# A change to a kernel

A Trainium2 kernel in raw Bass. Each change is traced through the code before it is run; then its result is given, and at the end why.

## The inputs

The reference program's inputs, by name, type and shape:

~~~text
x: float32 [2048, 256]
adj: int32 [2048, 2048]
L0_gnn_x2: float32 [2048, 256]
L0_gnn_v: float32 [2048, 256]
L1_gnn_in_W: float32 [256, 256]
L1_gnn_in_b: float32 [256]
L1_gnn_out_W: float32 [256, 256]
L1_gnn_out_b: float32 [256]
L1_gnn_r_W: float32 [256, 768]
L1_gnn_r_b: float32 [256]
L1_gnn_z_W: float32 [256, 768]
L1_gnn_z_b: float32 [256]
L1_gnn_h_W: float32 [256, 768]
L1_gnn_h_b: float32 [256]
L1_gnn_o1_W: float32 [256, 256]
L1_gnn_o1_b: float32 [256]
L1_gnn_o2_W: float32 [256, 256]
L1_gnn_o2_b: float32 [256]
L2_gnn_W_self: float32 [256, 256]
L2_gnn_b_self: float32 [256]
L2_gnn_W_nb: float32 [256, 256]
L2_gnn_b_nb: float32 [256]
L2_gnn_W_comb: float32 [512, 256]
L2_gnn_b_comb: float32 [256]
L3_gnn_WQ: float32 [256, 256]
L3_gnn_WK: float32 [256, 256]
L3_gnn_WV: float32 [256, 256]
L3_gnn_we: float32 [1, 32]
L3_gnn_be: float32 [1]
~~~

## The kernel

This version passes the check below. Parts that the changes do not touch are left out, as marked.

~~~python
from contextlib import ExitStack
import concourse.bass as bass
from concourse import mybir
ALU = mybir.AluOpType
ACT = mybir.ActivationFunctionType
F32 = mybir.dt.float32
F16 = mybir.dt.float16
BF16 = mybir.dt.bfloat16
I32 = mybir.dt.int32
AX_X = mybir.AxisListType.X
P = 128
N = 2048
D = 256
H = 8
HD = D // H
NT = N // P
DC = D // P
CW = 512
NC = N // CW
# ... lines 20 to 24 left out
def split_halves(nc, eng, hi, lo, src, scale, hi_done):
    nc.vector.tensor_scalar(hi, src, scale, None, ALU.mult).then_inc(hi_done[0], 1)
    hi_done[1] += 1
    eng.wait_ge(hi_done[0], hi_done[1])
    return nc.vector.scalar_tensor_tensor(lo, src, scale, hi, ALU.mult, ALU.subtract)
HG = P // HD
def stack_head(queue, h, stack, hi, lo, order, done):
    fc, r = divmod(h, HG)
    for g, half in enumerate(order):
        queue.dma_start(stack[g * HD:(g + 1) * HD, h, :],
                        (hi, lo)[half][r * HD:(r + 1) * HD, fc, :]).then_inc(done, 16)
    return 16 * len(order)
# ... lines 37 to 43 stand in the diff
    LAST = PAIRS - 1
    TW = 1024 if hard else 512
    TC = N // TW
    SC = 2
    SW = N // SC
    NB = 4
    CREDIT = 2 * SC * H
    BANKS = [0, 1] if hard else [0, 1, 2, 0, 1, 2, 0, 2]
    EARLY = 2 if hard else 3
    OB = 2 if hard else 1
    low = -2.0 ** 60 if hard else -BIG
    PT = F16 if hard else F32
    with ExitStack() as ctx:
        def sb(n, shape, dt):
            return ctx.enter_context(nc.sbuf_tensor(name + n, shape, dt))
        def sem(n):
            return ctx.enter_context(nc.semaphore(name + n))
        mask = sb("mask", [P, 2, N], F32)
        S = sb("S", [P, NB, N], F32)
        pt_hi = sb("pt_hi", [P, 2, N], F16)
        pt_lo = None if hard else sb("pt_lo", [P, 2, N], F16)
        mn = sb("mn", [P, NB, SC], F32)
        sums = sb("sums", [P, 2, H], F32)
        rinv = sb("rinv", [P, 2, H], F32)
# ... lines 68 to 74 stand in the diff
        adj_landed = [sem(f"adj_landed{b}") for b in range(2)]
        adj_used = sem("adj_used")
        scores_ready = sem("scores_ready")
        masked = sem("masked")
        probs_ready = sem("probs_ready")
        transposed = sem("transposed")
# ... lines 81 to 92 stand in the diff
        x_landed = sem("x_landed") if x_rows is not None else None
        beside_landed = sem("beside_landed") if beside else None
        passed_dve = sem("passed_dve")
        passed_pool = sem("passed_pool")
# ... lines 97 to 100 left out
        def bank(b, c):
            n = (TC * b + c) % len(BANKS)
            back = next(d for d in range(1, len(BANKS) + 1) if BANKS[(n - d) % len(BANKS)] == BANKS[n])
            return BANKS[n], back
        def bank_free(pe, i, j, c):
            u, b = spot(i, j)[:2]
            back = bank(b, c)[1]
            if hard:
                pe.wait_ge(half_read[c], u + 1)
                return
            units, user = divmod(c - back, TC)
            if user == TC - 1:
                pe.wait_ge(last_used, 2 + u + units + 1)
            else:
                pe.wait_ge(banks_used, (TC - 1) * (2 + u + units) + user + 1)
# ... lines 116 to 129 left out
        def _(sp):
            if stacks:
                for h in range(1, H):
                    for stack in stacks:
                        stack_head(sp, h, *stack, stack_landed[h - 1])
            if x_rows is not None:
                for landed in stack_landed:
                    sp.wait_ge(landed, 16 * 4 * len(stacks))
                sp.dma_start(X[:], x_rows).then_inc(x_landed, 16)
                for dst, src in beside:
                    sp.dma_start(dst, src).then_inc(beside_landed, 16)
            with sp.Fori(1, PAIRS) as i:
                for b in range(2):
                    sp.wait_ge(adj_used, 2 * i + b - 1)
                    sp.dma_start(adj_in[:, b, :],
                                 adj_tiles[bass.ds(2 * i + b, 1)].rearrange("o p n -> (o p) n")
                                 ).then_inc(adj_landed[b], 16)
            if beside:
# ... lines 148 to 157 stand in the diff
                        pool.wait_ge(adj_landed[b], 16 * i)
                    pool.wait_ge(masked, CREDIT + SC * H * (2 * i + b - 1))
                    pool.sem_inc(passed_pool, 1)
                    nc.gpsimd.tensor_scalar(mask[:, b, :], adj_in[:, b, :], 0.0, low, ALU.is_le, ALU.mult
                                            ).then_inc(unbiased, 1)
                    pool.wait_ge(unbiased, 2 * i + b + 1)
                    pool.sem_inc(passed_pool, 1)
                    nc.gpsimd.tensor_scalar(mask[:, b, :], mask[:, b, :], score_bias, None, ALU.add
                                            ).then_inc(adj_used, 1)
                pool.wait_ge(first_mask, 1)
                pool.sem_inc(adj_used, 1)
                make_mask(0, 1)
                with pool.Fori(1, PAIRS) as i:
                    for b in range(2):
                        make_mask(i, b)
# ... lines 173 to 181 stand in the diff
                    u, b, h, q = spot(i, j)
                    at = (j // H + 1) % 2
                    cols = slice(h * MW, (h + 1) * MW)
                    if h == 0:
# ... lines 186 to 190 left out
                        pool.sem_inc(passed_pool, 1)
                    part = nc.gpsimd.tensor_scalar(mask[:, at, cols], adj_in[:, at, cols], 0.0, low, ALU.is_le,
                                                   ALU.mult)
                    if h == PARTS - 1:
# ... lines 195 to 201 stand in the diff
                pool.wait_ge(first_mask, 1)
                pool.sem_inc(adj_used, 1)
                pair(0, False)
# ... lines 205 to 208 left out
        def _(pe):
            def scores(i, j, chunks):
                u, b, h, q = spot(i, j)
                if stacks and 0 < j < H and chunks[0] == 0 and (not isinstance(i, int) or i == 0):
                    pe.wait_ge(stack_landed[h - 1], 16 * 4 * len(stacks))
                for c in chunks:
                    pe.wait_ge(masked, CREDIT - SC + SC * u + c + 1)
                    for k in range(SW // CW):
                        col = c * SW + k * CW
                        last = nc.tensor.matmul(ps_S[:, c, k * CW:(k + 1) * CW],
                                                qs[:, h, bass.ds(q * P, P)] if not isinstance(q, int)
                                                else qs[:, h, q * P:(q + 1) * P],
                                                ks[:, h, col:col + CW], start=True, stop=True)
                    last.then_inc(scores_ready, 1)
            def flip(i, j, c):
                u, b, h, q = spot(i, j)
                src = hot[:, b % NB, :] if hard else S[:, b % NB, :]
                at, back = bank(b, c)
                pe.wait_ge(probs_ready, (NB if hard else 0) + u + 1)
                bank_free(pe, i, j, c)
                for k in range(TW // P):
                    last = nc.tensor.transpose(ps_T[:, at, k * P:(k + 1) * P],
                                               src[:, c * TW + k * P:c * TW + (k + 1) * P], ident[:])
                last.then_inc(transposed, 1)
            def weigh(i, j):
                u, b, h, q = spot(i, j)
                if hard:
                    for c in range(TC):
                        pe.wait_ge(half_read[c], u + 2)
                else:
                    pe.wait_ge(banks_used, (TC - 1) * (2 + u + 1))
# ... lines 240 to 242 left out
                halves = [pt_hi] if hard else [pt_hi, pt_lo]
                for t in range(NT):
                    for half in halves:
                        last = nc.tensor.matmul(ps_O[:, (j // H) % OB, h, :], half[:, b % 2, t * P:(t + 1) * P],
                                                vs[:, t, h, :], start=(t == 0 and half is pt_hi),
                                                stop=(t == NT - 1 and half is halves[-1]))
                last.then_inc(pv_done, 1)
            def slot(i, j):
# ... lines 251 to 257 left out
                if valid(i, j):
                    for c in range(EARLY, TC):
                        flip(i, j, c)
                if valid(i, j + 3):
                    scores(i, j + 3, [0])
# ... lines 263 to 269 stand in the diff
            run(pe, prologue, slot)
        @block.scalar
        def _(act):
            def exponent(i, j):
                u, b, h, q = spot(i, j)
                at = b % NB
                act.wait_ge(masked, CREDIT + SC * (u + 1))
                if hard:
                    act.wait_ge(transposed, TC * (u + 1))
                    nc.scalar.activation(hot[:, at, :], S[:, at, :], ACT.Exp, bias=mn[:, at, 1:2],
# ... lines 280 to 283 left out
            def high(i, j, c):
                u, b, h, q = spot(i, j)
                act.wait_ge(transposed, NB * TC + TC * u + c + 1)
                if c == 0:
                    act.wait_ge(pv_done, u + 1)
                nc.scalar.activation(pt_hi[:, b % 2, c * TW:(c + 1) * TW], ps_T[:, bank(b, c)[0], :], ACT.Copy
# ... lines 290 to 295 stand in the diff
            def low_out(i, j):
                u, b, h, q = spot(i, j)
                act.wait_ge(pv_done, 2 + u + 1)
                nc.scalar.activation(o_low[:, (j // H) % 2, :, :], ps_O[:, (j // H) % OB, :, HD:2 * HD], ACT.Copy
                                     ).then_inc(olow_ready, 1)
            def slot(i, j):
                if not hard and valid(i, j):
                    for c in range(TC - 1):
                        high(i, j, c)
# ... lines 305 to 312 stand in the diff
            def prologue():
                if hard:
                    act.sem_inc(half_read[0], 1)
                    act.sem_inc(probs_ready, NB)
                else:
                    act.sem_inc(last_used, 2)
# ... lines 319 to 321 left out
        def _(dve):
            def mask_chunk(i, j, c):
# ... lines 324 to 326 left out
                if c == 0:
                    if hard:
                        dve.wait_ge(probs_ready, u + 1)
                    else:
                        dve.wait_ge(transposed, TC * (u + 1))
# ... lines 332 to 334 left out
                dve.sem_inc(passed_dve, 1)
                cols = slice(c * SW, (c + 1) * SW)
                nc.vector.tensor_tensor_reduce(S[:, b % NB, cols], ps_S[:, c, :], mask[:, (j // H) % 2, cols], -scale,
                                               mn[:, b % NB, 0:1] if c else -scale * low / 2 if hard else 3.0e38,
                                               ALU.add, ALU.min, accum_out=mn[:, b % NB, c:c + 1]).then_inc(masked, 1)
            def take_half(i, j):
                u, b, h, q = spot(i, j)
                dve.wait_ge(transposed, NB * TC + TC * (u + 1))
                dve.wait_ge(pv_done, u + 1)
                nc.vector.tensor_copy(pt_hi[:, b % 2, TW:2 * TW], ps_T[:, bank(b, 1)[0], :]).then_inc(half_read[1], 1)
# ... lines 345 to 351 stand in the diff
                u, b, h, q = spot(i, j)
                at = (j // H) % 2
                dve.wait_ge(olow_ready, q + 1)
                nc.vector.tensor_tensor(o_sum[:, at], ps_O[:, (j // H) % OB, :, 0:HD], o_low[:, at], ALU.add
                                        ).then_inc(o_used, 1)
                if not hard:
                    nc.vector.reciprocal(rinv[:, at, :], sums[:, at, :]).then_inc(tail, 1)
            def normalise(i, j):
# ... lines 360 to 363 left out
                nc.vector.tensor_tensor(o_sum[:, at], o_sum[:, at],
                                        rinv[:, at, :].rearrange("p (h o) -> p h o", o=1).broadcast_to([P, H, HD]),
                                        ALU.mult).then_inc(tail, 1)
            def add_to_x(i, j):
                u, b, h, q = spot(i, j)
                at = (j // H) % 2
                if hard:
# ... lines 371 to 373 left out
                if x_rows is not None:
                    dve.wait_ge(x_landed, 16)
                xq = X[:, q, :] if isinstance(q, int) else X[:, bass.ds(q, 1), :].rearrange("p o d -> p (o d)")
                nc.vector.scalar_tensor_tensor(xq, o_sum[:, at].rearrange("p h d -> p (h d)"), out_scale, xq,
                                               ALU.mult, ALU.add)
            def slot(i, j):
# ... lines 380 to 384 left out
                if not hard and valid(i, j):
                    low_half(i, j, 0)
                    low_half(i, j, 1)
                if hard and valid(i, j):
                    take_half(i, j)
                if ending and not hard:
# ... lines 391 to 393 left out
                if not hard and valid(i, j):
# ... lines 395 to 397 left out
            def prologue():
                dve.sem_inc(masked, CREDIT)
                if hard:
                    dve.sem_inc(half_read[1], 1)
                else:
                    dve.sem_inc(banks_used, 2 * (TC - 1))
                dve.sem_inc(o_used, OB)
                first = nc.vector.tensor_scalar(mask[:, 0, :], adj_in[:, 0, :], 0.0, low, ALU.is_le, ALU.mult)
                if hard:
                    first.then_inc(unbiased, 1)
                    dve.wait_ge(unbiased, 1)
                    first = nc.vector.tensor_scalar(mask[:, 0, :], mask[:, 0, :], score_bias, None, ALU.add)
                first.then_inc(first_mask, 1)
                dve.wait_ge(first_mask, 1)
                for j in range(2):
# ... lines 413 to 419 stand in the diff
        def sb(n, shape, dt):
            return ctx.enter_context(nc.sbuf_tensor(name + n, shape, dt))
        def sem(n):
            return ctx.enter_context(nc.semaphore(name + n))
# ... lines 424 to 428 left out
        if update is not None:
            jobs, func, bias, YT = update
            ps_y = ctx.enter_context(nc.psum_tensor(name + "ps_y", [P, 4, CW], F32))
            ps_back = ctx.enter_context(nc.psum_tensor(name + "ps_back", [P, 2, 2, D], F32))
# ... lines 433 to 442 left out
        if XT is not None:
            ps = ctx.enter_context(nc.psum_tensor(name + "ps", [P, 2, CW], F32))
            flipped = sem("flipped")
            read = sem("read")
# ... lines 447 to 464 stand in the diff
                for n in range(2 * c, 2 * c + 2):
                    pe.wait_ge(y_ready, DC * (c + 1))
                    if n >= 2:
                        pe.wait_ge(x_updated, n - 1)
                    for k in range(2):
                        t = 2 * n + k
                        for fc in range(DC):
                            last = nc.tensor.transpose(ps_back[:, n % 2, k, fc * P:(fc + 1) * P],
                                                       YT[:, fc, t * P:(t + 1) * P], ident[:])
                    last.then_inc(y_back, 1)
            if update is not None:
                for c in range(NC):
                    for oc in range(DC):
# ... lines 478 to 480 left out
                        for k, (W, src) in enumerate(jobs):
                            for kc in range(DC):
                                last = nc.tensor.matmul(ps_y[:, n % 4, :], W[:, kc, oc * P:(oc + 1) * P],
                                                        src[:, kc, c * CW:(c + 1) * CW], start=(k == 0 and kc == 0),
# ... lines 485 to 489 left out
            if beside is not None:
                beside.products(pe)
            if XT is not None:
                for n, (fc, c) in enumerate(groups):
# ... lines 494 to 496 left out
                    for k in range(CW // P):
                        last = nc.tensor.transpose(ps[:, n % 2, k * P:(k + 1) * P],
                                                   X[:, c * (CW // P) + k, fc * P:(fc + 1) * P], ident[:])
                    last.then_inc(flipped, 1)
        @block.scalar
        def _(act):
            if update is not None:
                for n in range(NC * DC):
                    c, oc = divmod(n, DC)
                    act.wait_ge(y_made, n + 1)
                    nc.scalar.activation(YT[:, oc, c * CW:(c + 1) * CW], ps_y[:, n % 4, :], func,
                                         bias=bias[:, oc:oc + 1], scale=1.0).then_inc(y_ready, 1)
            if beside is not None:
                beside.copy_biases(act)
# ... lines 511 to 513 left out
            if beside is not None:
                beside.copies(act)
            if XT is not None:
                for n, (fc, c) in enumerate(groups):
                    act.wait_ge(flipped, n + 1)
                    nc.scalar.activation(XT[:, fc, c * CW:(c + 1) * CW], ps[:, n % 2, :], ACT.Copy
                                         ).then_inc(read, 1)
        @block.vector
        def _(dve):
            nc.vector.memset(eps[:], EPS).then_inc(eps_done, 1)
            if beside is not None:
                beside.bias_columns(dve)
# ... lines 526 to 529 left out
            for n in range(NT // 2):
                pair = slice(2 * n, 2 * n + 2)
                if update is not None:
                    dve.wait_ge(y_back, n + 1)
                    nc.vector.tensor_tensor(X[:, pair, :], ps_back[:, n % 2], X[:, pair, :], ALU.add
                                            ).then_inc(x_updated, 1)
                    dve.wait_ge(x_updated, n + 1)
                for t in range(2 * n, 2 * n + 2):
                    nc.vector.bn_stats(stats[:, t, :], X[:, t, :]).then_inc(stats_done, 1)
# ... lines 539 to 544 left out
            for t in range(NT):
                nc.vector.tensor_scalar(X[:, t, :], X[:, t, :], mean_var[:, t, 0:1], rstd[:, t:t + 1],
                                        ALU.subtract, ALU.mult).then_inc(normed, 1)
            if halves is not None:
                dve.wait_ge(normed, NT)
                nc.vector.tensor_scalar(halves[:, :, 0, :], X[:, :, :], STATE_SCALE, None, ALU.mult
                                        ).then_inc(hi_done, 1)
                dve.wait_ge(hi_done, 1)
                nc.vector.scalar_tensor_tensor(halves[:, :, 1, :], X[:, :, :], STATE_SCALE, halves[:, :, 0, :],
                                               ALU.mult, ALU.subtract)
            if beside is not None:
                beside.degree_parts(dve)
def gated_loads(ins, G, bload, gate_bias):
    loads = [(bload[:, s, :], ins[f"L1_gnn_{n}_b"]) for s, n in enumerate(("in", "out"))]
    for g, n in enumerate("rzh"):
        loads.append((G[:, :, g, :], ins[n + "WT"].rearrange("(c p) f -> p c f", p=P)))
        loads.append((gate_bias[:, g, :], ins[f"L1_gnn_{n}_b"]))
    return loads
class GatedWeights:
    EACH = GATES * D // 2
    def __init__(self, nc, ctx, ins, G, bload, cparts, sel):
        def sb(n, shape, dt):
            return ctx.enter_context(nc.sbuf_tensor("gw_" + n, shape, dt))
        def sem(n):
            return ctx.enter_context(nc.semaphore("gw_" + n))
        self.nc, self.ins, self.bload, self.cparts, self.sel = nc, ins, bload, cparts, sel
        self.Gflat = G[:].rearrange("p c g f -> p c (g f)")
        self.W = [sb("W0", [P, DC, D], F32), sb("W1", [P, DC, D], F32)]
        self.bcol = sb("bcol", [P, 2, DC, 6], F32)
        self.c_all = sb("c_all", [6, GATES * D], F32)
        self.piece = sb("piece", [6, 3, GATES * D], BF16)
        self.ps = ctx.enter_context(nc.psum_tensor("gw_ps", [P, 2, 2, CW], F32))
        self.psc = ctx.enter_context(nc.psum_tensor("gw_psc", [6, 2, CW], F32))
        self.landed = sem("landed")
# ... lines 579 to 584 left out
    def load(self, sp):
        for s, n in enumerate(("in", "out")):
            sp.dma_start(self.W[s][:], self.ins[f"L1_gnn_{n}_W"].rearrange("(c p) f -> p c f", p=P)
                         ).then_inc(self.landed, 16)
    def products(self, pe):
# ... lines 590 to 598 left out
        pe.wait_ge(self.landed, 16 * 2)
        for n in range(2 * DC):
# ... lines 601 to 603 left out
            for half in range(2):
                for kc in range(DC):
                    last = nc.tensor.matmul(self.ps[:, n % 2, half, 0:EACH], self.W[s][:, kc, fc * P:(fc + 1) * P],
# ... lines 607 to 609 left out
    def copy_biases(self, act):
        act.wait_ge(self.cmade, 1)
        for dst in (self.c_all[:], self.piece[:, 0, :]):
            self.nc.scalar.activation(dst.rearrange("p (a e) -> p a e", a=2), self.psc[:, :, 0:self.EACH], ACT.Copy
# ... lines 614 to 619 left out
    def link(self, dve, ins):
        ins.then_inc(self.chain, 1)
        self.count += 1
        dve.wait_ge(self.chain, self.count)
    def bias_columns(self, dve):
        nc = self.nc
        self.link(dve, nc.vector.memset(self.bcol[:], 0.0))
        for s in range(2):
            b = self.bload[:, s, :].rearrange("p (c o) -> p c o", o=1).broadcast_to([P, DC, 3])
            ins = nc.vector.tensor_copy(self.bcol[:, s, :, 3 * s:3 * s + 3], b)
        self.link(dve, ins)
# ... lines 631 to 640 left out
def soft_inputs(nc, xT, x2T, v, adj, adj_in, ks_stack, qs_stack, vs, in_scale):
    with ExitStack() as ctx:
        def sb(n, shape, dt):
            return ctx.enter_context(nc.sbuf_tensor("si_" + n, shape, dt))
        def sem(n):
            return ctx.enter_context(nc.semaphore("si_" + n))
        raw = [sb(f"raw{n}", [P, DC, N], F32) for n in range(2)]
        raw_v = sb("raw_v", [P, NT * H, HD], F32)
        landed = [[sem(f"landed{n}_{fc}") for fc in range(DC)] for n in range(2)]
# ... lines 650 to 655 left out
        stacks = (ks_stack, qs_stack)
        @block.sync
        def _(sp):
            for fc in range(DC):
                for n, src in enumerate((x2T, xT)):
                    sp.dma_start(raw[n][:, fc, :], src[fc * P:(fc + 1) * P, :]).then_inc(landed[n][fc], 16)
# ... lines 662 to 667 left out
            for b in range(2):
                sp.dma_start(adj_in[:, b, :], adj[b * P:(b + 1) * P, :]).then_inc(adj_landed, 16)
# ... lines 670 to 672 left out
        def _(dve):
            for fc in range(DC):
                for n, (stack, hi, lo, order) in enumerate(stacks):
                    dve.wait_ge(landed[n][fc], 16)
# ... lines 677 to 681 left out
def build_adjacency(nc, adj, stage, A, AT, halves, kept, deg_rows, ident16):
# ... lines 683 to 685 left out
    with ExitStack() as ctx:
# ... lines 687 to 691 left out
        landed = [ctx.enter_context(nc.semaphore(f"ba_landed{b}")) for b in range(2)]
# ... lines 693 to 701 left out
        def _(sp):
            for t in range(NT):
                if t >= 2:
                    sp.wait_ge(cast, t - 1)
                sp.dma_start(stage[:, t % 2, :], adj_tiles[t]).then_inc(landed[t % 2], 16)
        @block.scalar
        def _(act):
            for t in range(NT):
                act.wait_ge(landed[t % 2], 16 * (t // 2 + 1))
# ... lines 711 to 762 left out
def gated_steps(nc, A, AT, ST, halves, G, cparts, deg_rows, gate_bias, ident, work, kept):
    with ExitStack() as ctx:
        def sb(n, shape, dt):
            return ctx.enter_context(nc.sbuf_tensor("gs_" + n, shape, dt))
        def sem(n):
            return ctx.enter_context(nc.semaphore("gs_" + n))
# ... lines 769 to 790 left out
        TB = NT // 2
        TC = TB // NC
# ... lines 793 to 810 left out
        def _(pe):
            pe.sem_inc(gate_read, 2)
            pe.sem_inc(gate_ready, 1)
# ... lines 814 to 823 left out
            def chunk(s, c, n, first, last_chunk):
# ... lines 825 to 827 left out
                for m in range(MB):
                    if summed_before(s, c, m) is not None:
                        continue
                    src, fc = (AT, A)[m // DC], m % DC
# ... lines 832 to 841 left out
                for g in range(GATES):
# ... lines 843 to 845 left out
                    for oc in range(DC):
                        k = g * DC + oc
                        pe.wait_ge(gate_read, GB * n + k + 1)
                        pe.sem_inc(passed_pe, 1)
# ... lines 850 to 853 left out
                        if g < 2:
                            for kc in range(DC):
                                nc.tensor.matmul(out, G[:, 2 * DC + kc, g, cols], ST[:, kc, columns(c)],
                                                 start=False, stop=False)
                        for m in range(MB):
                            pe.wait_ge(msg_ready, 1 + MB * n + m + 1)
                            last = nc.tensor.matmul(out, G[:, m, g, cols], msg[:, m, :], start=False,
                                                    stop=(g < 2 and m == MB - 1))
                        if g == 2:
                            pe.wait_ge(rs_ready, DC * (n + 1))
                            for kc in range(DC):
                                last = nc.tensor.matmul(out, G[:, 2 * DC + kc, g, cols], r[:, kc, :],
# ... lines 866 to 869 left out
        def _(act):
            act.sem_inc(msg_ready, 1)
            def high(s, banks, late):
                for x, b in enumerate(banks):
                    act.wait_ge(flipped, turn(s, late, x) + 1)
                    nc.scalar.activation(halves[:, 2 * b:2 * b + 2, 0, :],
                                         ps_T[:, b % 2, :].rearrange("p (k f) -> p k f", k=2), ACT.Copy,
                                         scale=STATE_SCALE).then_inc(hi_done, 1)
            def chunk(s, c, n, first, last_chunk):
                if first:
                    high(s, LATE, True)
                for m in range(MB):
# ... lines 882 to 884 left out
                    else:
                        act.sem_inc(summed, 1)
# ... lines 887 to 891 left out
                for g, (out, func) in enumerate(((r, ACT.Sigmoid), (z, ACT.Sigmoid), (cand, ACT.Tanh))):
                    if last_chunk and g == GATES - 1:
                        high(s, EARLY, False)
# ... lines 895 to 901 left out
        def _(dve):
            dve.sem_inc(delta, 1)
            dve.sem_inc(lo_done, 2)
            def low_half(s, banks, late):
                for x, b in enumerate(banks):
                    dve.wait_ge(hi_done, turn(s, late, x) + 1)
                    nc.vector.scalar_tensor_tensor(halves[:, 2 * b:2 * b + 2, 1, :],
                                                   ps_T[:, b % 2, :].rearrange("p (k f) -> p k f", k=2), STATE_SCALE,
                                                   halves[:, 2 * b:2 * b + 2, 0, :], ALU.mult, ALU.subtract
                                                   ).then_inc(lo_done, 1)
            def chunk(s, c, n, first, last_chunk):
                if first:
                    low_half(s, LATE, True)
                st = ST[:, :, columns(c)]
                for oc in range(DC):
                    dve.wait_ge(gate_read, 2 + GB * n + oc + 1)
                    nc.vector.tensor_tensor(r[:, oc, :], r[:, oc, :], ST[:, oc, columns(c)], ALU.mult
# ... lines 919 to 928 left out
def feature_matmul(nc, name, YT, jobs, funcs, beside=()):
    func, bias = funcs
    with ExitStack() as ctx:
        ps = ctx.enter_context(nc.psum_tensor(name + "ps", [P, 4, CW], F32))
        made = ctx.enter_context(nc.semaphore(name + "made"))
        read = ctx.enter_context(nc.semaphore(name + "read"))
        if beside:
            loaded = ctx.enter_context(nc.semaphore(name + "loaded"))
        block = ctx.enter_context(nc.Block())
        banks = [(c, oc) for c in range(NC) for oc in range(DC)]
        if beside:
            @block.sync
            def _(sp):
                for dst, src in beside:
                    sp.dma_start(dst, src).then_inc(loaded, 16)
                sp.wait_ge(loaded, 16 * len(beside))
        @block.tensor
        def _(pe):
            for n, (c, oc) in enumerate(banks):
                if n >= 4:
                    pe.wait_ge(read, n - 3)
                for k, (W, XT) in enumerate(jobs):
                    for kc in range(DC):
                        last = nc.tensor.matmul(ps[:, n % 4, :], W[:, kc, oc * P:(oc + 1) * P],
                                                XT[:, kc, c * CW:(c + 1) * CW], start=(k == 0 and kc == 0),
                                                stop=(k == len(jobs) - 1 and kc == DC - 1))
                last.then_inc(made, 1)
        @block.scalar
        def _(act):
            for n, (c, oc) in enumerate(banks):
                act.wait_ge(made, n + 1)
                nc.scalar.activation(YT[:, oc, c * CW:(c + 1) * CW], ps[:, n % 4, :], func,
                                     bias=bias[:, oc:oc + 1], scale=1.0).then_inc(read, 1)
class MeanWeights:
    def __init__(self, nc, ctx, srcs, Wx, Wa, bias):
        def sb(n, shape, dt):
            return ctx.enter_context(nc.sbuf_tensor("mw_" + n, shape, dt))
        self.nc, self.srcs, self.Wx, self.Wa, self.bias = nc, srcs, Wx, Wa, bias
        self.WT = [sb("WT0", [P, DC, D], F32), sb("WT1", [P, DC, D], F32)]
        self.C = sb("C", [P, 2 * DC, D], F32)
        self.b = sb("b", [P, 2, DC], F32)
        self.bc = sb("bc", [P, DC], F32)
        self.ps = ctx.enter_context(nc.psum_tensor("mw_ps", [P, 2, DC, D], F32))
        self.psb = ctx.enter_context(nc.psum_tensor("mw_psb", [P, DC], F32))
        self.landed = ctx.enter_context(nc.semaphore("mw_landed"))
        self.made = ctx.enter_context(nc.semaphore("mw_made"))
    def load(self, sp):
        W_selfT, b_self, W_nbT, b_nb, W_comb, b_comb = self.srcs
        for s, (w, bb) in enumerate(((W_selfT, b_self), (W_nbT, b_nb))):
            sp.dma_start(self.WT[s][:], w.rearrange("(c p) f -> p c f", p=P)).then_inc(self.landed, 16)
            sp.dma_start(self.b[:, s, :], bb).then_inc(self.landed, 16)
        sp.dma_start(self.C[:], W_comb.rearrange("(c p) f -> p c f", p=P)).then_inc(self.landed, 16)
        sp.dma_start(self.bc[:], b_comb).then_inc(self.landed, 16)
    def products(self, pe):
        nc, C = self.nc, self.C
        pe.wait_ge(self.landed, 16 * 6)
# ... lines 985 to 996 left out
    def copies(self, dve):
        nc = self.nc
        dve.wait_ge(self.made, 1)
        nc.vector.tensor_copy(self.Wx[:], self.ps[:, 0])
        nc.vector.tensor_copy(self.Wa[:], self.ps[:, 1])
        dve.wait_ge(self.landed, 16 * 6)
        nc.vector.tensor_tensor(self.bias[:], self.psb[:], self.bc[:], ALU.add)
def mean_neighbours(nc, AT, halves, agg, deg_rows, ones16, weights):
    with ExitStack() as ctx:
# ... lines 1006 to 1019 left out
        def _(pe):
            for c in range(NC):
# ... lines 1022 to 1028 left out
                for fc in range(DC):
                    for t in range(NT):
                        for half in range(2):
                            last = nc.tensor.matmul(ps[:, c % 2, fc, :], halves[:, t, half, fc * P:(fc + 1) * P],
# ... lines 1033 to 1038 left out
        def _(dve):
            for c in range(NC):
# ... lines 1041 to 1045 left out
                dve.wait_ge(chain, 2 * c + 2)
                for fc in range(DC):
                    dve.wait_ge(made, DC * c + fc + 1)
                    nc.vector.tensor_tensor(agg[:, fc, c * CW:(c + 1) * CW], ps[:, c % 2, fc, :], rdeg[:, c % 2, :],
# ... lines 1050 to 1063 stand in the diff
        we_col = sb("we_col", [P, 2], F32)
        zero = sb("zero", [P, 1], F32)
        be_raw = sb("be_raw", [P, 1], F32)
# ... lines 1067 to 1072 stand in the diff
        hi_done = [sem("hi_done"), 0]
        high_done = sem("high_done")
        halves_done = sem("halves_done")
        stacked = sem("stacked")
        vmade = sem("vmade")
        vread = sem("vread")
        block = ctx.enter_context(nc.Block())
# ... lines 1080 to 1093 stand in the diff
                total += 16
            for m, (n, stack, order) in enumerate(((1, ks, K_ORDER), (0, qs, Q_ORDER))):
                for oc in range(DC):
                    sp.wait_ge(halves_done, m * EACH + NC * (oc + 1))
# ... lines 1098 to 1101 left out
        def _(pe):
            def project(ms):
                for m in ms:
# ... lines 1105 to 1107 left out
                    for kc in range(DC):
                        last = nc.tensor.matmul(ps[:, m % 4, :], W[n][:, kc, oc * P:(oc + 1) * P],
                                                XT[:, kc, c * CW:(c + 1) * CW], start=(kc == 0),
                                                stop=(kc == DC - 1))
                    last.then_inc(made, 1)
            def values(ts):
                for t in ts:
                    if t >= 2:
                        pe.wait_ge(vread, t - 1)
                    for kc in range(DC):
# ... lines 1118 to 1125 stand in the diff
        @block.scalar
        def _(act):
            act.wait_ge(consts, 1)
            for m, (n, oc, c) in enumerate(banks):
                act.wait_ge(made, m + 1)
                cols = slice(c * CW, (c + 1) * CW)
                nc.scalar.activation(full[n][:, oc, cols], ps[:, m % 4, :], ACT.Identity,
                                     bias=(zero[:] if n == 0 else we_col[:, 1:2]),
                                     scale=(q_scale if n == 0 else SCALING * k_scale)).then_inc(read, 1)
# ... lines 1135 to 1137 left out
        def _(dve):
# ... lines 1139 to 1145 left out
            def values(ts):
                for t in ts:
                    dve.wait_ge(vmade, t + 1)
                    pv = psv[:, t % 2, 0:D].rearrange("p (h d) -> p h d", h=H)
                    split_halves(nc, dve, vs[:, t, :, 0:HD], vs[:, t, :, HD:2 * HD], pv, v_scale, hi_done
                                 ).then_inc(vread, 1)
            dve.wait_ge(landed, 16 * LOADS)
            nc.vector.memset(zero[:], 0.0)
            nc.vector.tensor_scalar(score_bias[:], be_raw[:], q_scale * k_scale, None, ALU.mult)
            nc.vector.tensor_scalar(we_col[:, 1:2], we_col[:, 0:1], k_scale, None, ALU.mult).then_inc(consts, 1)
# ... lines 1156 to 1159 left out
def move(nc, name, pairs):
    with ExitStack() as ctx:
        moved = ctx.enter_context(nc.semaphore(name + "moved"))
        block = ctx.enter_context(nc.Block())
        @block.sync
        def _(sp):
            for dst, src in pairs:
                sp.dma_start(dst, src).then_inc(moved, 16)
            sp.wait_ge(moved, 16 * len(pairs))
def resnorm_kernel(nc, ins, out, spill):
    rows = "(t p) d -> p t d"
    ctx = ExitStack()
    with ctx:
        def sb(scope, name, shape, dt):
            return scope.enter_context(nc.sbuf_tensor(name, shape, dt))
        ident = sb(ctx, "ident", [P, P], F32)
        ident16 = sb(ctx, "ident16", [P, P], F16)
        ones16 = sb(ctx, "ones16", [P, P], F16)
        sel = sb(ctx, "sel", [6, 3], F32)
        move(nc, "consts", [(ident[:], ins["c_ident"]), (ident16[:], ins["c_ident16"]), (ones16[:], ins["c_ones"]),
                            (sel[:], ins["c_sel"])])
        X = sb(ctx, "X", [P, NT, D], F32)
        work = X[:].rearrange("p t d -> p (t d)")
# ... lines 1183 to 1188 stand in the diff
        def two_halves(room):
            both = room.bitcast(F16).rearrange("p (s c n) -> p s c n", s=2, c=DC)
            return both[:, 0], both[:, 1]
        IN_SCALE = 16.0
        with ExitStack() as att:
            qs = sb(att, "qs0", [P, H, N], F16)
            ks = sb(att, "ks0", [P, H, N], F16)
            vs = sb(att, "vs0", [P, NT, H, 2 * HD], F16)
            adj_in = sb(att, "adj_in0", [P, 2, N], I32)
            k_hi, k_lo = two_halves(side)
            q_hi, q_lo = two_halves(work)
# ... lines 1200 to 1206 stand in the diff
            AT = sb(graph, "AT", [P, NT, N], F16)
# ... lines 1208 to 1216 stand in the diff
                build_adjacency(nc, ins["adj"], work.bitcast(I32).rearrange("p (b n) -> p b n", b=2), A, AT, halves,
# ... lines 1218 to 1232 stand in the diff
                YT = sb(mean, "YT", [P, DC, N], F32)
                Wx = sb(mean, "Wx", [P, DC, D], F32)
                Wa = sb(mean, "Wa", [P, DC, D], F32)
                mb = sb(mean, "mb", [P, DC], F32)
                srcs = (ins["WselfT"], ins["L2_gnn_b_self"], ins["WnbT"], ins["L2_gnn_b_nb"],
# ... lines 1238 to 1244 stand in the diff
            ks = sb(att, "ks3", [P, H, N], F16)
# ... lines 1246 to 1255 stand in the diff
      "WQT": "L3_gnn_WQ", "WKT": "L3_gnn_WK", "WVT": "L3_gnn_WV"}
_PLAIN = ["x", "adj", "L0_gnn_v", "L1_gnn_in_W", "L1_gnn_in_b", "L1_gnn_out_W", "L1_gnn_out_b", "L1_gnn_r_b",
          "L1_gnn_z_b", "L1_gnn_h_b", "L1_gnn_o1_b", "L1_gnn_o2_b", "L2_gnn_b_self", "L2_gnn_b_nb",
          "L2_gnn_W_comb", "L2_gnn_b_comb", "L3_gnn_we", "L3_gnn_be"]
def kernel(**inputs):
# ... lines 1261 to 1265 left out
    host.update({n: _np.ascontiguousarray(_np.asarray(inputs[s]).T) for n, s in _T.items()})
# ... lines 1267 to 1269 left out
    host["L3_gnn_we"] = host["L3_gnn_we"].reshape(32, 1)
# ... lines 1271 to 1284 left out
~~~

## The check

Each version is built for the chip and then run in the instruction-level simulator with its race detector on. The run must end, and the outputs must be finite and agree with the reference within bounds. A version can fail by a data race, a semaphore race, a deadlock, NaN or inf, wrong values, a read of memory that it has not written, or a refusal by the build. The simulator fills memory that was never written with NaN and refuses most reads of bytes that still belong to an earlier tile.

## Change 1, to the kernel above

~~~diff
--- before.py
+++ after.py
@@ -37,7 +37,7 @@
 Q_ORDER = (0, 0, 1, 1)
 K_ORDER = (0, 1, 0, 1)
 def masked_attention(nc, name, qs, ks, vs, X, adj_in, adj, hard, scale, out_scale, score_bias,
-                     hot=None, stacks=(), x_rows=None, beside=()):
+                     ident, hot=None, stacks=(), x_rows=None, beside=()):
     adj_tiles = adj.rearrange("(t p) n -> t p n", p=P)
     PAIRS = NT // 2
     UNITS = 2 * H
@@ -68,7 +68,6 @@
         o_low = sb("o_low", [P, 2, H, HD], F32)
         o_sum = sb("o_sum", [P, 2, H, HD], F32)
         pt_full = None if hard else sb("pt_full", [P, 2, TW], F32)
-        ident = sb("ident", [P, P], PT)
         ps_S = ctx.enter_context(nc.psum_tensor(name + "psS", [P, SC, SW], F32))
         ps_T = ctx.enter_context(nc.psum_tensor(name + "psT", [P, max(BANKS) + 1, TW], PT))
         ps_O = ctx.enter_context(nc.psum_tensor(name + "psO", [P, OB, H, 2 * HD], F32))
@@ -81,12 +80,12 @@
         hi_ready = sem("hi_ready")
         last_used = sem("last_used")
         banks_used = sem("banks_used")
+        pool_high = sem("pool_high")
         pool_low = sem("pool_low")
         half_read = [sem(f"half_read{c}") for c in range(2)]
         pv_done = sem("pv_done")
         olow_ready = sem("olow_ready")
         o_used = sem("o_used")
-        ident_ready = sem("ident_ready")
         unbiased = sem("unbiased") if hard else None
         first_mask = sem("first_mask")
         stack_landed = [sem(f"stack_landed{h}") for h in range(1, H)] if stacks else []
@@ -148,10 +147,6 @@
                 sp.wait_ge(beside_landed, 16 * len(beside))
         @block.gpsimd
         def _(pool):
-            pool.memset(ident[:], 0.0).then_inc(ident_ready, 1)
-            pool.wait_ge(ident_ready, 1)
-            pool.affine_select(out=ident[:], in_=ident[:], compare_op=ALU.not_equal, fill=1.0, base=0,
-                               pattern=[[-1, P]], channel_multiplier=1).then_inc(ident_ready, 1)
             if hard:
                 def make_mask(i, b):
                     if not isinstance(i, int):
@@ -173,9 +168,12 @@
             else:
                 PARTS = 4
                 MW = N // PARTS
-                def low_last(i, j):
+                def split_last(i, j):
                     u, b, h, q = spot(i, j)
                     pool.wait_ge(last_used, 2 + u + 1)
+                    pool.sem_inc(passed_pool, 1)
+                    nc.gpsimd.tensor_copy(pt_hi[:, b % 2, N - TW:N], pt_full[:, b % 2, :]).then_inc(pool_high, 1)
+                    pool.wait_ge(pool_high, u + 1)
                     nc.gpsimd.tensor_tensor(pt_lo[:, b % 2, N - TW:N], pt_full[:, b % 2, :], pt_hi[:, b % 2, N - TW:N],
                                             ALU.subtract).then_inc(pool_low, 1)
                 def mask_part(i, j):
@@ -195,7 +193,7 @@
                         part.then_inc(adj_used, 1)
                 def pair(i, last):
                     for j in range(UNITS):
-                        low_last(i, j)
+                        split_last(i, j)
                         if j % H < PARTS and not (last and j >= H):
                             mask_part(i, j)
                 pool.sem_inc(pool_low, 2)
@@ -263,7 +261,6 @@
             def prologue():
                 pe.sem_inc(transposed, NB * TC)
                 pe.sem_inc(pv_done, 2)
-                pe.wait_ge(ident_ready, 2)
                 for j in range(2):
                     scores(0, j, [0, 1])
                 scores(0, 2, [0])
@@ -290,6 +287,7 @@
                                      ).then_inc(half_read[c] if hard else hi_ready, 1)
             def copy_last(i, j):
                 u, b, h, q = spot(i, j)
+                act.wait_ge(transposed, NB * TC + TC * (u + 1))
                 act.wait_ge(pool_low, u + 1)
                 nc.scalar.activation(pt_full[:, b % 2, :], ps_T[:, bank(b, TC - 1)[0], :], ACT.Copy
                                      ).then_inc(last_used, 1)
@@ -305,8 +303,9 @@
                 if valid(i, j + 1):
                     exponent(i, j + 1)
                 if valid(i, j):
-                    high(i, j, 0 if hard else TC - 1)
-                    if not hard:
+                    if hard:
+                        high(i, j, 0)
+                    else:
                         copy_last(i, j)
                 if previous(i, j, 1) and (j - 1) % H == H - 1:
                     low_out(i, j - 1)
@@ -345,7 +344,7 @@
             def low_half(i, j, c):
                 u, b, h, q = spot(i, j)
                 cols = slice(c * TW, (c + 1) * TW)
-                dve.wait_ge(hi_ready, TC * u + c + 1)
+                dve.wait_ge(hi_ready, (TC - 1) * u + c + 1)
                 nc.vector.tensor_tensor(pt_lo[:, b % 2, cols], ps_T[:, bank(b, c)[0], :], pt_hi[:, b % 2, cols],
                                         ALU.subtract).then_inc(banks_used, 1)
             def add_halves(i, j):
@@ -413,7 +412,8 @@
                     for c in range(SC):
                         mask_chunk(0, j, c)
             run(dve, prologue, slot)
-def layer_norm(nc, name, X, ident=None, XT=None, halves=None, saved=None, beside=None, update=None):
+def layer_norm(nc, name, X, ident=None, XT=None, halves=None, saved=None, beside=None, update=None,
+               loads=()):
     SAVES = 4
     PART = NT // SAVES
     with ExitStack() as ctx:
@@ -447,18 +447,24 @@
             hi_done = sem("hi_done")
         if saved is not None:
             written = sem("written")
+        if loads:
+            loaded = sem("loaded")
         block = ctx.enter_context(nc.Block())
         groups = [(fc, c) for c in range(NC) for fc in range(DC)]
         @block.sync
         def _(sp):
             if beside is not None:
                 beside.load(sp)
+            for dst, src in loads:
+                sp.dma_start(dst, src).then_inc(loaded, 16)
             if saved is not None:
                 for k in range(SAVES):
                     tiles = slice(k * PART, (k + 1) * PART)
                     sp.wait_ge(normed, (k + 1) * PART)
                     sp.dma_start(saved[:, tiles, :], X[:, tiles, :]).then_inc(written, 16)
                 sp.wait_ge(written, 16 * SAVES)
+            if loads:
+                sp.wait_ge(loaded, 16 * len(loads))
         @block.tensor
         def _(pe):
             def back(c):
@@ -1050,14 +1056,14 @@
                                             ALU.mult).then_inc(read, 1)
                 if c == 1:
                     mean_weights.copies(dve)
-def hard_inputs(nc, XT, adj, adj_in, WQT, WKT, WVT, we, be, qs, ks, vs, score_bias, q_scale, k_scale, v_scale):
+def hard_inputs(nc, XT, adj, adj_in, WQT, WK, WVT, we, be, qs, ks, vs, score_bias, q_scale, k_scale, v_scale):
     SCALING = float(HD) ** -0.5
     with ExitStack() as ctx:
         def sb(n, shape, dt):
             return ctx.enter_context(nc.sbuf_tensor("hi_" + n, shape, dt))
         def sem(n):
             return ctx.enter_context(nc.semaphore("hi_" + n))
-        W = [sb(f"W{n}", [P, DC, D], F32) for n in range(3)]
+        W = [sb("WQ", [P, DC, D], F32), WK, sb("WV", [P, DC, D], F32)]
         full = [sb(f"full{n}", [P, DC, N], F32) for n in range(2)]
         hi = [sb(f"hi{n}", [P, DC, N], F16) for n in range(2)]
         lo = [sb(f"lo{n}", [P, DC, N], F16) for n in range(2)]
@@ -1067,6 +1073,7 @@
         ps = ctx.enter_context(nc.psum_tensor("hi_ps", [P, 4, CW], F32))
         psv = ctx.enter_context(nc.psum_tensor("hi_psv", [P, 2, CW], F32))
         landed = sem("landed")
+        w_landed = sem("w_landed")
         consts = sem("consts")
         made = sem("made")
         read = sem("read")
@@ -1080,14 +1087,14 @@
         banks = [(n, oc, c) for n in (1, 0) for oc in range(DC) for c in range(NC)]
         EACH = NC * DC
         V_FIRST = NT // 4
-        LOADS = 3 + 5
+        LOADS = 5
         @block.sync
         def _(sp):
-            for n in (1, 2, 0):
-                sp.dma_start(W[n][:], (WQT, WKT, WVT)[n].rearrange("(c p) f -> p c f", p=P)).then_inc(landed, 16)
             for g in range(4):
                 sp.dma_start(we_col[g * HD:(g + 1) * HD, 0:1], we).then_inc(landed, 16)
             sp.dma_start(be_raw[:], be.rearrange("(o d) -> o d", o=1).broadcast_to([P, 1])).then_inc(landed, 16)
+            for dst, w in ((W[2], WVT), (W[0], WQT)):
+                sp.dma_start(dst[:], w.rearrange("(c p) f -> p c f", p=P)).then_inc(w_landed, 16)
             total = 0
             for b in range(2):
                 sp.dma_start(adj_in[:, b, :], adj[b * P:(b + 1) * P, :]).then_inc(stacked, 16)
@@ -1118,8 +1125,8 @@
                         last = nc.tensor.matmul(psv[:, t % 2, 0:D], XT[:, kc, t * P:(t + 1) * P], W[2][:, kc, :],
                                                 start=(kc == 0), stop=(kc == DC - 1))
                     last.then_inc(vmade, 1)
-            pe.wait_ge(landed, 16 * LOADS)
             project(range(EACH))
+            pe.wait_ge(w_landed, 16 * 2)
             values(range(V_FIRST))
             project(range(EACH, 2 * EACH))
             values(range(V_FIRST, NT))
@@ -1183,6 +1190,7 @@
         saved = spill.rearrange(rows, p=P)
         G = sb(ctx, "G", [P, 3 * DC, GATES, D], F32)
         side = G[:].rearrange("p c g f -> p (c g f)")[:, 0:DC * N]
+        WK = G[:].rearrange("p c g f -> p (c g f)")[:, DC * N:DC * (N + D)].rearrange("p (c f) -> p c f", c=DC)
         cparts = sb(ctx, "cparts", [6, GATES * D], BF16)
         gate_bias = sb(ctx, "gate_bias", [P, GATES, DC], F32)
         bload = sb(ctx, "bload", [P, 2, DC], F32)
@@ -1200,7 +1208,7 @@
             stacks = ((ks, k_hi, k_lo, K_ORDER), (qs, q_hi, q_lo, Q_ORDER))
             soft_inputs(nc, ins["xT"], ins["x2T"], ins["L0_gnn_v"], ins["adj"], adj_in, *stacks, vs, IN_SCALE)
             masked_attention(nc, "a0_", qs, ks, vs, X, adj_in, ins["adj"], False,
-                             float(HD) ** -0.5 / IN_SCALE ** 2, 1.0 / IN_SCALE, None, stacks=stacks,
+                             float(HD) ** -0.5 / IN_SCALE ** 2, 1.0 / IN_SCALE, None, ident, stacks=stacks,
                              x_rows=ins["x"].rearrange(rows, p=P),
                              beside=gated_loads(ins, G, bload, gate_bias))
         with ExitStack() as graph:
@@ -1208,9 +1216,13 @@
             halves = sb(graph, "halves", [P, NT, 2, D], F16)
             ST = sb(graph, "ST", [P, DC, N], F32)
             deg_rows = sb(graph, "deg_rows", [6, N], F16)
+            o1 = sb(graph, "o1", [P, DC, D], F32)
+            ob = sb(graph, "ob", [P, 2, DC], F32)
             with ExitStack() as between:
                 gated = GatedWeights(nc, between, ins, G, bload, cparts, sel)
-                layer_norm(nc, "n0_", X, ident, ST, halves, saved, gated)
+                layer_norm(nc, "n0_", X, ident, ST, halves, saved, gated,
+                           loads=[(o1[:], ins["o1T"].rearrange("(c p) f -> p c f", p=P)),
+                                  (ob[:, 0, :], ins["L1_gnn_o1_b"]), (ob[:, 1, :], ins["L1_gnn_o2_b"])])
             with ExitStack() as propagation:
                 A = sb(propagation, "A", [P, NT, N], F16)
                 kept = propagation.enter_context(nc.psum_tensor("kept", [P, 2 * DC, CW], F32))
@@ -1218,15 +1230,10 @@
                                 kept, deg_rows, ident16)
                 gated_steps(nc, A, AT, ST, halves, G, cparts, deg_rows, gate_bias, ident, work, kept)
             with ExitStack() as read_out:
-                o1 = sb(read_out, "o1", [P, DC, D], F32)
                 o2 = sb(read_out, "o2", [P, DC, D], F32)
-                ob = sb(read_out, "ob", [P, 2, DC], F32)
                 HT = sb(read_out, "HT", [P, DC, N], F32)
-                move(nc, "ld1", [(o1[:], ins["o1T"].rearrange("(c p) f -> p c f", p=P)),
-                                 (o2[:], ins["o2T"].rearrange("(c p) f -> p c f", p=P)),
-                                 (ob[:, 0, :], ins["L1_gnn_o1_b"]),
-                                 (ob[:, 1, :], ins["L1_gnn_o2_b"])])
-                feature_matmul(nc, "r1_", HT, [(o1, ST)], (ACT.Tanh, ob[:, 0, :]), beside=[(X[:], saved)])
+                feature_matmul(nc, "r1_", HT, [(o1, ST)], (ACT.Tanh, ob[:, 0, :]),
+                               beside=[(o2[:], ins["o2T"].rearrange("(c p) f -> p c f", p=P)), (X[:], saved)])
                 layer_norm(nc, "n1_", X, ident, ST, halves, update=([(o2, HT)], ACT.Identity, ob[:, 1, :], ST))
             with ExitStack() as mean:
                 agg = sb(mean, "agg", [P, DC, N], F32)
@@ -1238,7 +1245,8 @@
                         ins["L2_gnn_W_comb"], ins["L2_gnn_b_comb"])
                 mean_neighbours(nc, AT, halves, agg, deg_rows, ones16, (srcs, Wx, Wa, mb))
                 XT = side.rearrange("p (c n) -> p c n", c=DC)
-                layer_norm(nc, "n2_", X, ident, XT, update=([(Wx, ST), (Wa, agg)], ACT.Relu, mb, YT))
+                layer_norm(nc, "n2_", X, ident, XT, update=([(Wx, ST), (Wa, agg)], ACT.Relu, mb, YT),
+                           loads=[(WK, ins["WKT"].rearrange("(c p) f -> p c f", p=P))])
         Q_SCALE, K_SCALE, V_SCALE = 64.0, 256.0, 64.0
         with ExitStack() as att:
             qs = sb(att, "qs3", [P, H, N], F16)
@@ -1246,10 +1254,10 @@
             vs = sb(att, "vs3", [P, NT, H, 2 * HD], F16)
             score_bias = sb(att, "score_bias", [P, 1], F32)
             adj_in = sb(att, "adj_in3", [P, 2, N], I32)
-            hard_inputs(nc, XT, ins["adj"], adj_in, ins["WQT"], ins["WKT"], ins["WVT"], ins["L3_gnn_we"],
+            hard_inputs(nc, XT, ins["adj"], adj_in, ins["WQT"], WK, ins["WVT"], ins["L3_gnn_we"],
                         ins["L3_gnn_be"], qs, ks, vs, score_bias, Q_SCALE, K_SCALE, V_SCALE)
             masked_attention(nc, "a3_", qs, ks, vs, X, adj_in, ins["adj"], True, 2.0 ** 66, 1.0 / (V_SCALE * H),
-                             score_bias[:], hot=side.bitcast(F16).rearrange("p (b n) -> p b n", b=4))
+                             score_bias[:], ident16, hot=side.bitcast(F16).rearrange("p (b n) -> p b n", b=4))
         layer_norm(nc, "n3_", X, saved=out.rearrange(rows, p=P))
 _T = {"xT": "x", "x2T": "L0_gnn_x2", "rWT": "L1_gnn_r_W", "zWT": "L1_gnn_z_W", "hWT": "L1_gnn_h_W",
       "o1T": "L1_gnn_o1_W", "o2T": "L1_gnn_o2_W", "WselfT": "L2_gnn_W_self", "WnbT": "L2_gnn_W_nb",
~~~

### Trace

1. The diff, hunk by hunk.
 - `masked_attention` gains an `ident` parameter. Its own SBUF `ident`, the semaphore `ident_ready`, the Pool `memset`/`affine_select` and PE's `wait_ge(ident_ready, 2)` go.
 - Semaphore `pool_high` is added. `low_last` becomes `split_last`, which also writes the last 512 columns of `pt_hi`.
 - ACT's `copy_last` gains a wait on `transposed`; ACT no longer runs `high(i, j, TC - 1)` in soft mode.
 - DVE's `low_half` threshold changes from `TC * u` to `(TC - 1) * u`.
 - `layer_norm` gains `loads` and a semaphore `loaded`.
 - `hard_inputs` takes a resident `WK`; `LOADS` goes 8 to 5; semaphore `w_landed` is added; PE's waits move.
 - The top level adds `WK` as a view of the tail of `G`, moves `o1` and `ob` to `graph` scope, loads `o2` in `feature_matmul`, and passes `ident` or `ident16`.

2. Identity. The soft call passes `..., None, ident, stacks=`, so `score_bias=None` and `ident` is the F32 tile, matching `S` and `ps_T` (PT = F32). The hard call passes `score_bias[:], ident16, hot=`, F16 against F16 `hot` and `ps_T`. Who writes them before `flip`? `move(nc, "consts", ...)` loads both, and its `sp.wait_ge(moved, 16 * len(pairs))` holds that block until all four loads land. The removed PE wait guarded only the local tile; the scores in the PE prologue read `qs` and `ks`, not `ident`.

3. `hi_ready` counts. In soft mode TC = 2048/512 = 4. ACT's slot runs `for c in range(TC - 1): high(i, j, c)`, three increments a unit. At u=0 the DVE waits are 1, 2 for the shown `low_half(i, j, 0)` and `(…, 1)`, and 3 for c=2. At u=1 they are 4, 5, 6; at u=127, 382 to 384. The total is 3·128 = 384, so the last wait is met exactly and none is met early. The old factor of 4 belonged to the fourth `high`, now gone.

4. Is `copy_last` ordered after the transpose it reads? Formerly the preceding `high(TC-1)` waited `NB*TC + TC*u + 3 + 1`. The new wait is `NB * TC + TC * (u + 1)`, the same number: 20 at u=0, 24 at u=1. PE seeds `transposed` with 16 and increments after the last transpose of each flip. It is the same order, stated on the new first reader.

5. PSUM bank reuse. Chunk 3 sits in bank 0 for even b and bank 2 for odd b. PE's `bank_free` waits `last_used >= 2 + u + units + 1` when the former user is chunk TC-1. `copy_last` is now the only reader of that chunk, and its completion increments `last_used`. Chunks 0 to 2 still go through `banks_used`, raised by DVE after ACT's `hi_ready`. No reader is left uncovered.

6. `split_last` data. Pool waits `last_used >= 2 + u + 1`: 3 at u=0, with ACT's seed of 2, so `pt_full[:, b % 2]` has landed. `tensor_copy` reads F32 SBUF and writes F16 SBUF; no PSUM operand reaches GpSimd. The subtract then reads that `pt_hi`. The Trainium skill's GPSIMD page says consecutive Pool instructions do not order the cores; here `pool.wait_ge(pool_high, u + 1)` stands between them, with one increment per unit (1 at u=0, 128 at u=127). The order is closed by semaphore.

7. Can Pool overwrite `pt_hi` slot b%2 while PE's `weigh` of unit u-2 still reads it? ACT at c=0 waits `pv_done >= u + 1`; PE seeded 2, so at u=2 the value 3 means unit 0's product finished. ACT then runs `high` c=0..2 and later, in the same slot, `copy_last`, whose `last_used` Pool waits on. The chain is PE, ACT, Pool. At u=0 and 1 the seed meets it and there is no earlier reader. DVE's `low_half` touches only columns 0 to 1535.

8. Does `weigh` of unit u wait for the Pool-written `pt_hi`? The printed line waits `banks_used`; lines 240 to 242 are left out. Pool already wrote the last quarter of `pt_lo`, read by the same matmuls, so the passing version needs an order after `pool_low`'s subtract. That subtract follows `pool_high`, hence the copy too. A stale `hi_ready` wait in those lines would matter, but none is printed.

9. Does the longer Pool chain deadlock? `copy_last` waits `pool_low >= u + 1`, seeded 2, thus `split_last` of u-2. `split_last` at u itself waits only for ACT's `copy_last(u)` and then its own `pool_high`. The added edges point from Pool to Pool and from PE's flips to ACT, the latter already there. No new cycle arises.

10. `layer_norm` loads. In `n0_`, SP issues three DMAs on `n0_loaded` and ends with a wait for 48; `n2_` waits 16. Normed saves share the queue but use `written`. With empty `loads`, both uses of `loaded` are skipped.

11. `WK` bytes. `G` holds 6·3·256 = 4608 F32 per partition. `side` takes 0:4096, `WK` takes 4096:4608, exactly DC·D = 512. Its load is in `n2_`, after `gated_steps` last read `G`; `n2_` writes XT into `side` only, disjoint. `hot` is `side` as well. `WK` is an access pattern, and `W[1]` is sliced as `W[n][:, kc, ...]`, legal for it.

12. `hard_inputs` order. `banks` lists n=1 first, so `project(range(EACH))` covers eight banks using `WK` and XT, both finished in `n2_`. Values need `W[2]`, and the later projects need `W[0]`; `pe.wait_ge(w_landed, 16 * 2)` precedes both, and exactly two DMAs raise it. DVE's `16 * LOADS` = 80 matches four `we` loads plus `be`. PE reads none of these five.

13. `o1`, `ob`, `o2`. `o1` and `ob` load in `n0_` and are read in `r1_`, under the same names, with fresh bytes held across the graph scope. `o2` lands with X under `r1_loaded`, 32 in all, before `n1_` reads it.

14. Space in `propagation`, bytes per partition. AT and A 131072, halves 16384, ST 16384, deg_rows 4096, X 16384, G 18432, constants 1024+12, cparts 1536, gate_bias 24, bload 16: 205364. `o1` and `ob` add 2048+16, giving 207428. Against about 208 KiB there remain about 5,400. `gated_steps`' own tiles (lines 769 to 790) are left out, so the total cannot be formed; a 4096-byte tile would fit.

15. Weighing. No printed line yields a race, stall, wrong count or illegal operand. The riskiest new access is Pool's write to `pt_hi`, closed by `pool.wait_ge(last_used, 2 + u + 1)` behind ACT's `pv_done` wait, with `pool_high` closing the read after it. What stays open is space in `propagation` and the unseen lines of `weigh`. The forecast is a pass, with a build refusal for space the chief alternative.

Verdict before the run: it passes the check (chance of passing: 82 in 100).

### Result

The version passed the check.

## Why change 1 passed

A near version failed with a data race:

~~~text
PsumBankConflict: PSUM bank conflict (core 0): Activation READ(a0_psT) and the earlier PE WRITE(a0_psT) both use PSUM bank 4, partitions 0-31, and nothing orders them: the earlier instruction is PE instruction #28 and engine Activation is only synchronized with PE instructions through #22.
Prior Instruction I-614 :  PE Matmult out=[dt.float32@a0_psT_set+384:[[1536, 128], [1, 128]]] in=[dt.float32@ident_set:[[128, 128], [1, 128]], dt.float32@a0_S_set+1920:[[8192, 128], [1, 128]]] start_tensor_calc=True stop_tensor_calc=True is_transpose=True tile_size=(128, 128) tile_position=(0, 0)  update:S[a0_transposed]++1
[cut]
~~~

From that version to this one:

~~~diff
--- before.py
+++ after.py
@@ -288,4 +288,5 @@
             def copy_last(i, j):
                 u, b, h, q = spot(i, j)
+                act.wait_ge(transposed, NB * TC + TC * (u + 1))
                 act.wait_ge(pool_low, u + 1)
                 nc.scalar.activation(pt_full[:, b % 2, :], ps_T[:, bank(b, TC - 1)[0], :], ACT.Copy
~~~

The easiest place to break is ACT's read of the last chunk in `copy_last`. Before the change `high(i, j, TC - 1)` ran first and carried the wait `transposed, NB * TC + TC * u + c + 1`, which is 20 at u=0; the change removes that call in soft mode. The remaining `high` calls stop at c=2 and wait for 19. `pool_low` does not help: Pool seeds it with 2, so `u + 1` is already met at u=0.

PE flips chunk 3 late. It lands in bank 0 of `ps_T`, and `bank_free` first waits for `banks_used` 7 against a seed of 6, so for DVE to finish chunk 0. ACT can arrive earlier. The new line `act.wait_ge(transposed, NB * TC + TC * (u + 1))` asks for 20, the increment of chunk 3's last transpose.

The near version lacks only that line. Its message names a PE write of `a0_psT` at column 384 from `S` column 1920: the last transpose of chunk 3. PSUM bank 4 is bank 0 of `ps_T`, behind the four banks of `ps_S`. ACT was synchronized through #22, the write is #28. The Activation read is likely `copy_last`, which the message does not name.

The rule is the message's: two engines on one bank and the same 32-partition quadrant (here bank 4, partitions 0-31) need an order. The Trainium skill's PSUM page calls such an overlap a hardware error; a chip run is not run.

The trace in hindsight. The deciding step is step 4: it saw that `high(TC-1)` had carried the wait, and recounted 20 at u=0 and 24 at u=1; both hold. Step 15 named Pool's write to `pt_hi` as the riskiest access, while the near run points to the `ps_T` read that step 4 closed. Step 8 rested on the left-out lines of `weigh`, step 14 on the left-out tiles of `gated_steps`; step 3's wait of 3 for c=2 assumes a `low_half` call that is not printed. The pass settles those doubts for the build and simulator only: space sufficed, and the race detector found no missing order in `weigh`.

To carry over. When a change removes an instruction that read a PSUM bank first, check which wait went with it, and recount whether the next reader on that engine still waits for the last PE write into that bank, leaving out waits that a seed already meets.
